# A change to a kernel

A Trainium2 kernel in Tile for eight cores. Each change is traced through the code before it is run; then its result is given, and at the end why.

## The reference

~~~python
import numpy as np
import jax
import jax.numpy as jnp
def _softmax(x, axis=-1):
    return jax.nn.softmax(x, axis=axis)
def _gelu(x):
    return jax.nn.gelu(x, approximate=True)
def _silu(x):
    return jax.nn.silu(x)
def _sigmoid(x):
    return jax.nn.sigmoid(x)
def _layernorm(x, axis=-1, eps=1e-05):
    m = jnp.mean(x, axis=axis, keepdims=True)
    v = jnp.var(x, axis=axis, keepdims=True)
    return (x - m) / jnp.sqrt(v + eps)
def _scatter_add(tgt, idx, src, axis=0):
    return tgt.at[idx].add(src)
def _segment_sum(src, seg, n):
    return jax.ops.segment_sum(src, seg, n)
kernel_name = 'mk_seq_postln_d1_jaxref_r8_cc7ee3'
def setup_float32(seed: int=0):
    np.random.seed(seed)
    _w = jnp.asarray
    def _L0_attn_setup():
        import jax, jax.numpy as jnp
        import numpy as np
        EMBED_DIM = 128
        NUM_HEADS = 16
        HEAD_DIM = EMBED_DIM // NUM_HEADS
        WL_CHANNELS = 16
        BATCH = 1
        SEQ = 128
        KERR = 2.7e-18 * 1000000.0
        SCALE = 1.0 / np.sqrt(HEAD_DIM)
        W_INIT = 0.02
        key = jax.random.key(0)
        ks = jax.random.split(key, 7)
        x = jax.random.normal(ks[0], (BATCH, SEQ, EMBED_DIM), dtype=jnp.float32)
        Wq = jax.random.normal(ks[1], (EMBED_DIM, EMBED_DIM), dtype=jnp.float32) * W_INIT
        Wk = jax.random.normal(ks[2], (EMBED_DIM, EMBED_DIM), dtype=jnp.float32) * W_INIT
        Wv = jax.random.normal(ks[3], (EMBED_DIM, EMBED_DIM), dtype=jnp.float32) * W_INIT
        Wo = jax.random.normal(ks[4], (EMBED_DIM, EMBED_DIM), dtype=jnp.float32) * W_INIT
        bq = jnp.zeros((EMBED_DIM,), jnp.float32)
        bk = jnp.zeros((EMBED_DIM,), jnp.float32)
        bv = jnp.zeros((EMBED_DIM,), jnp.float32)
        bo = jnp.zeros((EMBED_DIM,), jnp.float32)
        phase_modulators = jax.random.normal(ks[5], (WL_CHANNELS, NUM_HEADS), dtype=jnp.float32)
        interference_weights = jnp.ones((WL_CHANNELS,), jnp.float32)
        return {'x': x, 'Wq': Wq, 'bq': bq, 'Wk': Wk, 'bk': bk, 'Wv': Wv, 'bv': bv, 'Wo': Wo, 'bo': bo, 'phase_modulators': phase_modulators, 'interference_weights': interference_weights}
    _L0_attn_in = _L0_attn_setup()
    def _L0_ffn_setup():
        import jax, jax.numpy as jnp
        import numpy as np
        TOP_K = 2
        key = jax.random.key(0)
        ks = jax.random.split(key, 5)
        B, T, D, F, E = (2, 256, 128, 512, 8)
        x = jax.random.normal(ks[0], (B, T, D), dtype=jnp.float32)
        router_w = jax.random.normal(ks[1], (D, E + 1), dtype=jnp.float32) * 0.02
        router_b = jax.random.normal(ks[2], (E + 1,), dtype=jnp.float32) * 0.02
        w1 = jax.random.normal(ks[3], (E, D, F), dtype=jnp.float32) * 0.02
        w2 = jax.random.normal(ks[4], (E, F, D), dtype=jnp.float32) * 0.02
        return {'x': x, 'router_w': router_w, 'router_b': router_b, 'w1': w1, 'w2': w2}
    _L0_ffn_in = _L0_ffn_setup()
    _d = {'L0_attn_x': _L0_attn_in['x'], 'L0_attn_Wq': _L0_attn_in['Wq'], 'L0_attn_bq': _L0_attn_in['bq'], 'L0_attn_Wk': _L0_attn_in['Wk'], 'L0_attn_bk': _L0_attn_in['bk'], 'L0_attn_Wv': _L0_attn_in['Wv'], 'L0_attn_bv': _L0_attn_in['bv'], 'L0_attn_Wo': _L0_attn_in['Wo'], 'L0_attn_bo': _L0_attn_in['bo'], 'L0_attn_phase_modulators': _L0_attn_in['phase_modulators'], 'L0_attn_interference_weights': _L0_attn_in['interference_weights'], 'L0_ffn_router_w': _L0_ffn_in['router_w'], 'L0_ffn_router_b': _L0_ffn_in['router_b'], 'L0_ffn_w1': _L0_ffn_in['w1'], 'L0_ffn_w2': _L0_ffn_in['w2']}
    _x0 = _d['L0_attn_x']
    _d['L0_attn_x'] = jax.random.normal(jax.random.fold_in(jax.random.key(0), 1), (4, 1024, 128), dtype=_x0.dtype)
    del _x0
    return _d
def reference_float32(L0_attn_x, L0_attn_Wq, L0_attn_bq, L0_attn_Wk, L0_attn_bk, L0_attn_Wv, L0_attn_bv, L0_attn_Wo, L0_attn_bo, L0_attn_phase_modulators, L0_attn_interference_weights, L0_ffn_router_w, L0_ffn_router_b, L0_ffn_w1, L0_ffn_w2):
    def _L0_attn_ref(x, Wq, bq, Wk, bk, Wv, bv, Wo, bo, phase_modulators, interference_weights):
        import jax, jax.numpy as jnp
        import numpy as np
        EMBED_DIM = 128
        NUM_HEADS = 16
        HEAD_DIM = EMBED_DIM // NUM_HEADS
        WL_CHANNELS = 16
        BATCH = 1
        SEQ = 128
        KERR = 2.7e-18 * 1000000.0
        SCALE = 1.0 / np.sqrt(HEAD_DIM)
        W_INIT = 0.02
        B, S, E = x.shape
        H, D = (NUM_HEADS, HEAD_DIM)
        def proj(W, b):
            y = jnp.einsum('bse,ef->bsf', x, W) + b
            return y.reshape(B, S, H, D).transpose(0, 2, 1, 3)
        Q = proj(Wq, bq)
        K = proj(Wk, bk)
        V = proj(Wv, bv)
        cos_pm = jnp.cos(phase_modulators)
        def wl_step(acc, wl):
            cpm, iw = wl
            m = cpm[None, :, None, None]
            Qw = Q * m
            Kw = K * m
            scores = jnp.einsum('bhqd,bhkd->bhqk', Qw, Kw) * SCALE
            scores = scores * jnp.cos(KERR * scores * scores)
            attn = jax.nn.softmax(scores, axis=-1)
            out = jnp.einsum('bhqk,bhkd->bhqd', attn, V)
            return (acc + out * iw, None)
        acc0 = jnp.zeros((B, H, S, D), x.dtype)
        acc, _ = jax.lax.scan(wl_step, acc0, (cos_pm, interference_weights))
        combined = acc / WL_CHANNELS
        combined = combined.transpose(0, 2, 1, 3).reshape(B, S, E)
        return jnp.einsum('bse,ef->bsf', combined, Wo) + bo
    def _L0_ffn_ref(x, router_w, router_b, w1, w2):
        import jax, jax.numpy as jnp
        import numpy as np
        TOP_K = 2
        E = w1.shape[0]
        logits = x @ router_w + router_b
        probs = jax.nn.softmax(logits, axis=-1)
        top_v, top_i = jax.lax.top_k(probs, TOP_K)
        gates = jnp.sum(jax.nn.one_hot(top_i, E + 1, dtype=x.dtype) * top_v[..., None], axis=-2)
        h = jax.nn.gelu(jnp.einsum('btd,edf->ebtf', x, w1), approximate=False)
        y = jnp.einsum('ebtf,efd->ebtd', h, w2)
        out = jnp.einsum('bte,ebtd->btd', gates[..., :E], y) + gates[..., E:] * x
        return out
    x = L0_attn_x
    x = _layernorm(x + _L0_attn_ref(x, L0_attn_Wq, L0_attn_bq, L0_attn_Wk, L0_attn_bk, L0_attn_Wv, L0_attn_bv, L0_attn_Wo, L0_attn_bo, L0_attn_phase_modulators, L0_attn_interference_weights), axis=-1)
    x = _layernorm(x + _L0_ffn_ref(x, L0_ffn_router_w, L0_ffn_router_b, L0_ffn_w1, L0_ffn_w2), axis=-1)
    return x
_drawn_inputs = setup_float32
def setup_float32(seed=0):
    import zlib
    import numpy as np
    out = dict(_drawn_inputs(seed))
    spreads = {'L0_attn_bq': (0.0, 0.8),
     'L0_attn_bk': (0.0, 0.8),
     'L0_attn_bv': (0.0, 0.375),
     'L0_attn_bo': (0.0, 0.1),
     'L0_attn_interference_weights': (1.0, 0.6)}
    factors = {'L0_attn_Wq': 8.0,
     'L0_attn_Wk': 8.0,
     'L0_attn_Wv': 8.0,
     'L0_attn_Wo': 2.925,
     'L0_attn_phase_modulators': 8.0,
     'L0_ffn_router_w': 6.429,
     'L0_ffn_router_b': 8.0,
     'L0_ffn_w1': 5.623,
     'L0_ffn_w2': 5.541}
    for name, (base, spread) in spreads.items():
        noise = np.random.default_rng([zlib.crc32(name.encode()), seed]).standard_normal(out[name].shape)
        drawn = base * np.exp(spread * noise) if base else spread * noise
        out[name] = jnp.asarray(drawn.astype(out[name].dtype))
    for name, factor in factors.items():
        out[name] = (out[name] * factor).astype(out[name].dtype)
    return out
def setup_inputs():
    return {k: jnp.asarray(v).astype(jnp.bfloat16) for k, v in setup_float32(0).items()}
def reference(**inputs):
    out = reference_float32(**{k: v.astype(jnp.float32) for k, v in inputs.items()})
    return jax.tree.map(lambda v: v.astype(jnp.bfloat16), out)
~~~

## The kernel

This version passes the check below. Parts that the changes do not touch are left out, as marked.

~~~python
import math
import ml_dtypes
import numpy as np
from concourse import bass, mybir
N_CORES = 8
H, W, D = 16, 16, 8
E_DIM = 128
SEQ, QN = 1024, 512
KT = SEQ // 128
QC = QN // 128
J = 3
NE, F = 8, 512
EPS = 1e-5
LOG2E = 1.0 / math.log(2.0)
T_SCALE = LOG2E / math.sqrt(D) * 256.0
MAGIC = 12582912.0
TWO_PI = 2.0 * math.pi
TWO_PI_HI = 6.28125
PI_HI = 3.140625
KERR = 2.7e-18 * 1000000.0
LIMIT = (100.0 * 256.0 / T_SCALE) ** 2
VS = 32 * H
BF = mybir.dt.bfloat16
F32 = mybir.dt.float32
F32R = mybir.dt.float32r
I16 = mybir.dt.int16
I32 = mybir.dt.int32
ALU = mybir.AluOpType
ACT = mybir.ActivationFunctionType
AX = mybir.AxisListType
NT = 2 * H
AHEAD, SKEW, POOL_END, ACT_END, LATE = 1, 6, 4, 1, 0.2
HALVED = ()
PA_BUFS, UD_BUFS, UP_BUFS, NZ_BUFS, NM_BUFS = 4, 6, 3, 12, 3
GROUPS = ((0, 8), (8, 16), (16, 24), (24, 28), (28, 30), (30, 31), (31, 32))
def grp(T):
    return next(g for g in GROUPS if g[0] <= T < g[1])
def n_chunks(g):
    return 2 if g[1] - g[0] == 8 else 4
def n_kt(k):
    return KT if k[3] < 0 else KT // 2
def plan():
    STEP, DT, LAT = 0.265, 0.02, 0.25
    chans = [(T, (T + k) % 4, i, u) for T in range(NT) for i in range(2) for k in range(4) for u in ((0, 1) if T in HALVED else (-1,))]
    lin = []
    chan_left, mm_left = [16 if T in HALVED else 8 for T in range(NT)], [0] * NT
    ops = []
    free = dict(PE=0.0, ACT=0.2, DVE=1.4, POOL=0.0)
    done = {}
    queue = {g: [] for g in range(4)}
    cur = {g: None for g in range(4)}
    bufs = dict(ACT=PA_BUFS, DVE=UD_BUFS, POOL=UP_BUFS)
    owner, sc_free, rel = {}, [0.0, 0.0], []
    score_n, evac_n, full_prev = 0, 0, False
    norm_q, rb_out, wo_q, wo_cnt = [], [], [], 0
    nz_free, nm_free = NZ_BUFS, NM_BUFS
    pre = dict(PE=[], ACT=[], DVE=[], POOL=[])
    for j in range(J):
        pre["DVE"].append((("vscale", j), 2.3, 4.5 * j, None, False))
    for k, n in enumerate((9, 10, 11, 0, 1, 2, 3, 4, 5, 6, 7, 8)):
        pre["PE"].append((("proj", n), 0.25, 11.6 + 2.6 * k, None, True))
        pre["ACT"].append((("hi", n), 0.5, 0.0, ("proj", n), False))
        if n < 9:
            pre["DVE"].append((("lo", n), 0.66, 0.0, ("hi", n), False))
        else:
            pre["PE"].append((("nrm", n), 0.15, 0.0, ("hi", n), False))
        if k > 6:
            c = k - 7
            pre["PE" if c % 2 else "DVE"].append((("chk", c), 0.5, 0.0, ("chk", c - 1) if c else ("nrm", 11), False))
    nz_done, zc_done, norm_n = 0, 0, 0
    t = 0.0
    def have(key, lat=LAT):
        return key in done and done[key] + lat <= t
    def load(g, dur):
        soon = sum(n_kt(k) * (1.0 if done["tile", k] <= t + dur + 0.3 else LATE) for k in queue[g])
        return soon + (n_kt(cur[g][0]) - cur[g][1] if cur[g] else 0)
    def oldest():
        return min(k[0] for k in chans + lin)
    def pick(on_act, dur):
        if not chans and (on_act or not lin):
            return None
        T0 = oldest()
        cand = [c + (0,) for c in chans[:32] if c[0] <= T0 + AHEAD]
        if not on_act:
            cand = lin + cand
        cand = [k for k in cand if have(("evac", k[0] // 2, 1 if k[3] == 0 else 3), 0.1)]
        if not cand:
            return None
        k = min(cand, key=lambda k: (load(k[1], dur) + SKEW * (k[0] - T0), k))
        T = k[0]
        if k[:4] in chans:
            chans.remove(k[:4])
            chan_left[T] -= 1
            mm_left[T] += n_kt(k) if on_act else J * n_kt(k)
            if not on_act:
                lin.extend(k[:4] + (j,) for j in range(1, J))
        else:
            lin.remove(k)
        return k
    def release_t16(k):
        h = k[0] // 2
        if not any(c[0] // 2 == h for c in chans + lin):
            done["t16", h] = max(free.values())
    def run(eng, dur, op, key=None):
        ops.append((t, len(ops), op))
        free[eng] = t + dur
        if key:
            done[key] = t + dur
    while wo_cnt < NT:
        for r in [r for r in rel if r[0] <= t]:
            rel.remove(r)
            bufs[r[1]] += 1
        for eng in pre:
            if free[eng] <= t and pre[eng]:
                key, dur, t0, dep, sc = pre[eng][0]
                if t >= t0 and (dep is None or have(dep)):
                    ok = [x for x in sc_free if x <= t] if sc else [0]
                    if ok:
                        if sc:
                            sc_free.remove(ok[0])
                        pre[eng].pop(0)
                        run(eng, dur, key, key)
                        if key[0] == "lo" or (key[0] == "hi" and key[1] >= 9):
                            sc_free.append(t + dur + LAT)
                        if eng == "PE":
                            full_prev = True
        if free["ACT"] <= t:
            h, c = divmod(evac_n, 4)
            if nz_done < NT and have(("pv", nz_done)) and nz_free:
                nz_free -= 1
                run("ACT", 0.48, ("nz", nz_done), ("nz", nz_done))
                nz_done += 1
            elif evac_n < 4 * H and have(("score", h, c)):
                run("ACT", 0.905, ("evac", h, c), ("evac", h, c))
                sc_free.append(t + 0.905 + LAT)
                evac_n += 1
            elif bufs["ACT"] and len(chans) > ACT_END:
                k = pick(True, 3.6)
                if k:
                    bufs["ACT"] -= 1
                    owner[k] = "ACT"
                    run("ACT", 3.6 if k[3] < 0 else 1.89, ("aexp", k), ("tile", k))
                    queue[k[1]].append(k)
                    release_t16(k)
        if free["DVE"] <= t:
            a, b = next(g for g in GROUPS if g[0] <= min(zc_done, NT) - 1 < g[1]) if zc_done else (0, 99)
            if zc_done == b and ("recip", a) not in done and have(("zc", b - 1)):
                run("DVE", 2.2 if b - a == 8 else 1.1, ("recip", a), ("recip", a))
                norm_q += list(range(a, b))
            elif rb_out and have(("rb", rb_out[0])) and nm_free:
                T = rb_out.pop(0)
                nm_free -= 1
                nz_free += 1
                run("DVE", 0.67, ("norm", T), ("norm", T))
                sc_free.append(t + 0.67 + LAT)
                wo_q.append(T)
        for eng, dur in (("DVE", 1.2), ("POOL", 3.65)):
            if free[eng] <= t and bufs[eng] and (eng == "DVE" or len(chans) * J + len(lin) > POOL_END):
                k = pick(False, dur)
                if k:
                    bufs[eng] -= 1
                    owner[k] = eng
                    run(eng, dur if k[3] < 0 else 0.535 * dur, ("lexp", k, eng == "POOL"), ("tile", k))
                    queue[k[1]].append(k)
                    release_t16(k)
        if free["PE"] <= t:
            h, c = divmod(score_n, 4)
            sc_ok = [x for x in sc_free if x <= t]
            op = None
            if score_n < 4 * H and sc_ok and (h < 2 or have(("t16", h - 2))) and (h < 4 or have(("lo", 3 * (h // 4) - 1))):
                sc_free.remove(sc_ok[0])
                run("PE", 0.55, ("score", h, c), ("score", h, c))
                score_n += 1
                full_prev = True
            elif zc_done < nz_done and have(("nz", zc_done)) and (zc_done not in [g[0] for g in GROUPS] or zc_done == 0
                                                                 or have(("recip", [g[0] for g in GROUPS if g[1] == zc_done][0]))):
                run("PE", 0.3 if n_chunks(grp(zc_done)) == 2 else 0.6, ("zc", zc_done), ("zc", zc_done))
                zc_done += 1
                full_prev = True
            elif norm_q and sc_ok and have(("recip", grp(norm_q[0])[0])) and (
                    len(rb_out) == 0 and (t - done.get(("norm", norm_q[0] - 1), 0) > 5 or nz_free < 3 or score_n == 4 * H)):
                T = norm_q.pop(0)
                sc_free.remove(sc_ok[0])
                run("PE", 0.3 if n_chunks(grp(T)) == 2 else 0.6, ("rb", T), ("rb", T))
                rb_out.append(T)
                full_prev = True
            elif wo_q and have(("norm", wo_q[0])):
                T = wo_q.pop(0)
                nm_free += 1
                run("PE", 0.4, ("wo", T, wo_cnt == NT - 1))
                wo_cnt += 1
                full_prev = True
            else:
                mms = []
                for g in range(4):
                    if cur[g] is None:
                        ready = sorted((done["tile", k] + LAT, n) for n, k in enumerate(queue[g])
                                       if (k[0] < 2 or have(("nz", k[0] - 2))) and (owner[k] == "ACT" or have(("vscale", k[4]))))
                        ready = [(queue[g][n][0], r, n) for r, n in ready if r <= t]
                        if ready:
                            cur[g] = [queue[g].pop(min(ready)[2]), 0]
                    if cur[g]:
                        k, kt = cur[g]
                        T = k[0]
                        mm_left[T] -= 1
                        mms.append([k, kt + (4 if k[3] == 1 else 0), False, False])
                        if mm_left[T] == 0 and chan_left[T] == 0:
                            done["pv", T] = t + STEP
                        if kt == n_kt(k) - 1:
                            rel.append((t + STEP + LAT, owner[k]))
                            cur[g] = None
                        else:
                            cur[g][1] = kt + 1
                if mms:
                    run("PE", STEP + (0.109 if full_prev else 0.0), ("pv", mms))
                    full_prev = False
        t += DT
        assert t < 2000.0
    ops.sort(key=lambda o: o[:2])
    ends = {}
    for mm in (mm for _, _, op in ops if op[0] == "pv" for mm in op[1]):
        key = mm[0][:2]
        mm[2] = key not in ends
        ends[key] = mm
    for mm in ends.values():
        mm[3] = True
    return [op for _, _, op in ops]
def _tables():
    scales = [float(np.float32(2.0 ** (-j / J)).astype(ml_dtypes.bfloat16)) for j in range(J)]
    shifts = [-math.log2(a) for a in scales]
    p = np.arange(128)
    ident = np.eye(128, dtype=np.float32)
    sel = np.zeros((128, 248), np.float32)
    for s in range(8):
        sel[16 * s + 8, 120 + s] = 1.0
    seliw = np.zeros((128, 2, 128), np.float32)
    for par in range(2):
        for s in range(8):
            w = 4 * (2 * par + s % 2) + s // 2
            seliw[w, par, 16 * s:16 * s + 16] = 1.0 / W
    blk = (p[:, None] // 8 == np.arange(16)[None, :]).astype(np.float32)
    tab = np.concatenate([sel, blk, seliw.reshape(128, -1)], 1)
    r = (p % 32) // 8
    masks = np.stack([-(r == 1).astype(np.float32), -(r == 2).astype(np.float32)], 1)
    return scales, shifts, tab.astype(ml_dtypes.bfloat16), masks, ident
def input_shard_spec():
    return {"L0_attn_x": (("core_a", "core_b"), None, None)}
def kernel(tc, ins, outs):
    nc = tc.nc
    scales, shifts, tab_np, masks_np, ident_np = _tables()
    x = ins["L0_attn_x"]
    out = outs[0]
    ident_d = nc.inline_tensor(ident_np.astype(ml_dtypes.bfloat16))
    tab_d = nc.inline_tensor(tab_np)
    mask_d = nc.inline_tensor(masks_np.astype(np.float32))
    identf_d = nc.inline_tensor(ident_np)
    def row(name):
        return ins[name][:].rearrange("(o n) -> o n", o=1)
    half = nc.sync.partition_id() % 2
    with tc.sbuf_pool(name="const", bufs=1) as cp, \
            tc.psum_pool(name="ps", bufs=1) as pp, \
            tc.sbuf_pool(name="scores", bufs=1) as tp16:
        wp_cm = tc.sbuf_pool(name="work", bufs=1)
        wp = wp_cm.__enter__()
        nz_cm = tc.sbuf_pool(name="norm", bufs=1)
        nzp = nz_cm.__enter__()
        def slot(name):
            return nzp.tile([128, 1024], BF, name=name, tag="nz", bufs=NZ_BUFS)
        xk = slot("xk")[:].rearrange("p (c e) -> p c e", c=KT)
        bpad = slot("bpad")[0:1, :].rearrange("p (n h r d) -> p n h r d", n=2, h=H, r=4)
        raw = slot("raw")
        braw = raw[0:1, 0:384].rearrange("p (n e) -> p n e", n=3)
        iw16 = raw[0:16, 384:385]
        pmb = raw[:, 512:768]
        ident = raw[:, 768:896]
        coef = slot("coef")
        kk, c2 = coef[:, 0:512].bitcast(F32), coef[:, 512:1024].bitcast(F32)
        xkT = slot("xkT")
        wpad = slot("wpad")[:].rearrange("p (n h r d) -> p n h r d", n=2, h=H, r=4)
        hi_ts = slot("hi_t")
        sq_ts = slot("sq")
        misc = slot("misc")
        tab = misc[:, 0:520]
# ... lines 284 to 286 left out
        mask = cp.tile([128, 2], F32, name="mask")
        identf = cp.tile([128, 128], F32, name="identf")
        bo = cp.tile([1, 128], BF, name="bo")
        xq = cp.tile([128, QC, E_DIM], BF, name="xq")
        rw = cp.tile([128, NE + 1], BF, name="rw")
        rb = cp.tile([1, NE + 1], BF, name="rb")
        nc.sync.dma_start(out=xk.rearrange("p (u c) e -> p u (c e)", u=2), in_=x[0].rearrange("(u p c) e -> p u (c e)", u=2, p=128))
        nc.scalar.dma_start(out=pmb, in_=ins["L0_attn_phase_modulators"][:, :].rearrange("w h -> (w h)").partition_broadcast(128))
        nc.sync.dma_start(out=ident, in_=ident_d[:, :])
        nc.scalar.dma_start(out=wraw[:, 0, :], in_=ins["L0_attn_Wq"][:, :])
        nc.sync.dma_start(out=wraw[:, 1, :], in_=ins["L0_attn_Wk"][:, :])
# ... lines 298 to 301 left out
        nc.sync.dma_start(out=braw[:, 2, :], in_=row("L0_attn_bv"))
        nc.sync.dma_start(out=tab, in_=tab_d[:, :])
        nc.sync.dma_start(out=identf[:], in_=identf_d[:, :])
        nc.sync.dma_start(out=iw16, in_=ins["L0_attn_interference_weights"][:].rearrange("(n o) -> n o", o=1))
        nc.sync.dma_start(out=bo[:], in_=row("L0_attn_bo"))
        nc.sync.dma_start(out=xq[:], in_=x[0, bass.ds(half * QN, QN), :].rearrange("(p c) e -> p c e", p=128))
        nc.sync.dma_start(out=rw[:], in_=ins["L0_ffn_router_w"][:, :])
        nc.sync.dma_start(out=rb[:], in_=row("L0_ffn_router_b"))
        woe = cp.tile([128, H, 128], BF, name="woe")
        wo_v = ins["L0_attn_Wo"][:, :].rearrange("(h d) e -> d h e", d=D)
        ENGINES = {mybir.EngineType.PE, mybir.EngineType.Activation, mybir.EngineType.DVE, mybir.EngineType.Pool}
        sel = cp.tile([128, 248], F32R, name="sel")
        selb = cp.tile([128, 16, 128], F32R, name="selb")
        fill = cp.tile([1, 2, 128], BF, name="fill")
        ones = cp.tile([1, 128], BF, name="ones")
        vst = cp.tile([128, J * KT * VS + 16], BF, name="vst")
        cexp = cp.tile([128, W * H], F32, name="cexp")
        cdve = cp.tile([128, W * H], F32, name="cdve")
        hi_n = [0]
        bcol = cp.tile([128, 10], F32, name="bcol")
        mbc = cp.tile([128, 8], F32, name="mbc")
        QT = [cp.tile([128, QN], BF, name=f"QT{i}") for i in range(4)]
        KTt = [cp.tile([128, SEQ], BF, name=f"KT{i}") for i in range(4)]
        projs, his, sqs = {}, {}, {}
        half_pe = nc.tensor.partition_id() % 2
        xq_cols = xkT[:, bass.ds(half_pe * QN, QN)]
        def vblk(j, k0, k1, lo, hi):
            return vst[:, 16 + (j * KT + k0) * VS:16 + (j * KT + k1) * VS].rearrange("p (a m) -> p a m", m=32)[:, :, lo:hi]
        def wblk(n, i):
            return wpad[:, n, 4 * i:4 * i + 4].rearrange("p g r d -> p (g r d)")
        def pad_heads(eng, dst, src, n, h0, h1):
            eng.tensor_copy(dst[:, n, h0:h1], src[:, n, D * h0:D * h1].rearrange("p (h d) -> p h d", d=D).unsqueeze(2).to_broadcast([src.shape[0], h1 - h0, 4, D]))
        def emit_proj(n):
            if n < 9:
                i, m, cc = n // 3 + 1, min(n % 3, 1), max(n % 3 - 1, 0)
                w_ = wblk(m, i)
            else:
                i, m, cc = 0, min(n - 9, 1), max(n - 10, 0)
                w_ = wraw[:, m, :]
            projs[n] = pp.tile([128, 512], F32, name="pj", tag="sc", bufs=2)
            nc.tensor.matmul(projs[n][:], lhsT=w_, rhs=xq_cols if m == 0 else xkT[:, 512 * cc:512 * cc + 512], start=True, stop=True)
        def split_hi(ps, m, i):
            hi_t = (hi_ts if hi_n[0] != 2 else sq_ts)[:, 512 * (hi_n[0] % 2):512 * (hi_n[0] % 2) + 512]
            hi_n[0] += 1
            nc.scalar.activation(hi_t, ps, ACT.Identity, bias=mbc[:, 4 * m + i:4 * m + i + 1], scale=mask[:, m:m + 1])
            return hi_t
        def split_lo(dst, ps, hi_t, m, i):
            nc.vector.scalar_tensor_tensor(dst, ps, bcol[:, 4 * m + i:4 * m + i + 1], hi_t, op0=ALU.add, op1=ALU.add)
        def emit_hi(n):
            if n < 9:
                i, m = n // 3 + 1, min(n % 3, 1)
                his[n] = split_hi(projs[n][:], m, i)
            else:
                m = min(n - 9, 1)
                sqs[n] = sq_ts[:, 512 * (n % 2):512 * (n % 2) + 512]
                nc.scalar.activation(sqs[n], projs[n][:], ACT.Square, bias=bcol[:, 8 + m:9 + m])
        def emit_lo(n):
            i, m, cc = n // 3 + 1, min(n % 3, 1), max(n % 3 - 1, 0)
            dst = QT[i][:] if m == 0 else KTt[i][:, 512 * cc:512 * cc + 512]
            split_lo(dst, projs[n][:], his[n], m, i)
        warm = cp.tile([128, 1024], BF, name="warm")
        def keep_busy(n, tag, bufs, ps=None):
            if ps is None:
                ps = pp.tile([128, 512], F32, name="warmp", tag=tag, bufs=bufs)
            for _ in range(n):
                nc.tensor.matmul(ps[:], lhsT=warm[:, 0:128], rhs=warm[:, bass.ds(half_pe * QN, QN)], start=True, stop=True)
            return ps
        order = tc.manual_schedule(engines=ENGINES)
        order.__enter__()
# ... lines 371 to 376 left out
        for j in range(J):
            nc.gpsimd.memset(vblk(j, 0, KT, 8, 9), scales[j])
        for n in range(2):
            pad_heads(nc.gpsimd, wpad, wraw, n, 4, 16)
        nc.gpsimd.tensor_copy(selb[:].rearrange("p v (s m) -> p (v s) m", m=16), ident.unsqueeze(2).to_broadcast([128, 128, 16]))
        nc.gpsimd.tensor_copy(sel[:], tab[:, 0:248])
        nc.gpsimd.memset(fill[:], 1.0)
        for n in range(2):
            nc.gpsimd.memset(fill[:, n, :].rearrange("p (c r) -> p c r", c=4)[:, :, 0:8 * n + 8], 0.0)
        nc.gpsimd.memset(woe[:], 0.0)
        nc.vector.memset(ones[:], 1.0)
        nc.vector.memset(scratch, 0.0)
        nc.scalar.activation(scratch, scratch, ACT.Sin)
        nc.vector.memset(vst[:, 0:12 * VS].rearrange("p (a m) -> p a m", m=32)[:, :, 0:16], 0.0)
        nc.vector.tensor_scalar(kk, pmb, 1.0 / math.pi, MAGIC, op0=ALU.mult, op1=ALU.add)
        nc.vector.tensor_scalar(kk, kk, MAGIC, None, op0=ALU.subtract)
        nc.vector.scalar_tensor_tensor(c2, kk, -PI_HI, pmb, op0=ALU.mult, op1=ALU.add)
        nc.vector.scalar_tensor_tensor(c2, kk, -(math.pi - PI_HI), c2, op0=ALU.mult, op1=ALU.add)
        nc.vector.tensor_scalar(c2, c2, 3.1415925, -3.1415925, op0=ALU.min, op1=ALU.max)
        for hv in range(2):
            tp = pp.tile([128, 512], BF, name="tp", tag="pv", bufs=2)
            for c in range(4):
                nc.tensor.transpose(tp[:, 128 * c:128 * c + 128], xk[:, 4 * hv + c, :], ident)
            if hv == 1:
                for n in range(2):
# ... lines 402 to 404 left out
        bps = pp.tile([128, 10], F32, name="bps", tag="wo", bufs=1)
# ... lines 406 to 411 left out
        for n in range(2):
            nc.vector.tensor_scalar(mbc[:, 4 * n:4 * n + 4], bcol[:, 4 * n:4 * n + 4], mask[:, n:n + 1], None, op0=ALU.mult)
        nc.scalar.activation(c2, c2, ACT.Sin)
        nc.scalar.activation(scratch, scratch, ACT.Exp)
        blocks, vps = [], []
        for m, cc, tag, bufs in ((0, 0, "zc", 1), (1, 0, "pv", 2), (1, 1, "sc", 2)):
            ps = pp.tile([128, 512], F32, name="pj0", tag=tag, bufs=bufs)
# ... lines 419 to 421 left out
        for hv in range(2):
            ps = pp.tile([128, 512], F32, name="pv0", tag="wo" if hv == 0 else "pv", bufs=1 + hv)
# ... lines 424 to 437 left out
        def emit_vscale(j):
            src = [vps[hv][:].rearrange("p (a d) -> p a d", d=D) for hv in range(2)]
            for hv in range(2):
                nc.vector.tensor_scalar(vblk(j, 4 * hv, 4 * hv + 4, 0, 8), src[hv], scales[j], None, op0=ALU.mult)
            for hv in range(2):
                nc.vector.scalar_tensor_tensor(vblk(j, 4 * hv, 4 * hv + 4, 9, 16), src[hv][:, :, 0:7], scales[j],
                                               vblk(j, 4 * hv, 4 * hv + 4, 0, 7), op0=ALU.mult, op1=ALU.subtract)
        iwc = cp.tile([128, 2], F32, name="iwc")
        flag = cp.tile([1, 1], I32, name="flag")
        chk = {}
        def emit_nrm(n):
            if n == 9:
                chk["np"] = pp.tile([128, KT + QC, H], F32, name="nps", tag="wo", bufs=1)
            for c in range(4):
                nc.tensor.matmul(chk["np"][:, 4 * (n - 9) + c, :], lhsT=sqs[n][:, 128 * c:128 * c + 128], rhs=tab[:, 248:264], start=True, stop=True)
        def emit_chk(k):
# ... lines 454 to 457 left out
            elif k == 1:
                chk["nmp"] = pp.tile([16, 2, 128], F32, name="nmp", tag="wo", bufs=1)
# ... lines 460 to 466 left out
            elif k == 3:
                npt = pp.tile([128, 18], F32, name="npt", tag="wo", bufs=1)
                chk["pt"], chk["iw"] = npt[0:1, 0:16], npt[:, 16:18]
                nc.tensor.transpose(chk["pt"], chk["pr"], identf[0:16, 0:16])
                for par in range(2):
                    nc.tensor.matmul(chk["iw"][:, par:par + 1], lhsT=tab[0:16, 264 + 128 * par:392 + 128 * par], rhs=iw16, start=True, stop=True)
            else:
                nmax = norms[0:1, 35:36]
                nc.vector.tensor_reduce(nmax, chk["pt"], axis=AX.X, op=ALU.max)
                nc.vector.tensor_scalar(flag[:], nmax, LIMIT, None, op0=ALU.is_le)
                nc.vector.tensor_scalar(flag[:], flag[:], -1.0, 1.0, op0=ALU.mult, op1=ALU.add)
                nc.vector.tensor_copy(iwc[:], chk["iw"])
        t16s, scs, tiles, pvs, nzs, zcs, rs, rbps, nms = {}, {}, {}, {}, {}, {}, {}, {}, {}
        pools = {}
        def col_of(T, g, i):
            w, h = 4 * (2 * (T % 2) + i) + g, T // 2
            return slice(w * H + h, w * H + h + 1)
        def part(u):
            return slice(0, KT * QN) if u < 0 else slice(KT * QN // 2 * u, KT * QN // 2 * (u + 1))
        def emit_score(h, c):
            i, g = h // 4, h % 4
            if (h, c) == (1, 0):
                keep_busy(7, "zc", 1)
            if c == 0:
                t16s[h] = tp16.tile([128, SEQ * QN // 128], I16, name="t16", bufs=2)
            ps = scs[h, c] = pp.tile([128, 1024], F32, name="sc", tag="sc", bufs=2)
            for b in range(2):
                kt = 2 * c + b
                nc.tensor.matmul(ps[:, 512 * b:512 * b + 512], lhsT=KTt[i][32 * g:32 * g + 24, 128 * kt:128 * kt + 128],
                                 rhs=QT[i][32 * g:32 * g + 24, :], start=True, stop=True)
        def emit_evac(h, c):
            nc.scalar.activation(t16s[h][:, 1024 * c:1024 * c + 1024], scs[h, c][:], ACT.Copy, scale=T_SCALE)
        def emit_act_exp(key):
            T, g, i, u, j = key
            tiles[key] = pt = wp.tile([128, SEQ * QN // 128], BF, name="pa", bufs=PA_BUFS)
            nc.scalar.activation(pt[:, part(u)], t16s[T // 2][:, part(u)], ACT.Exp, scale=cexp[:, col_of(T, g, i)])
        def emit_lin_exp(key, on_pool):
            T, g, i, u, j = key
            if on_pool:
                ut = wp.tile([128, SEQ * QN // 128], I16, name="up", bufs=UP_BUFS)
            else:
                ut = wp.tile([128, SEQ * QN // 128], I16, name="ud", bufs=UD_BUFS)
            tiles[key] = ut.bitcast(BF)
            (nc.gpsimd if on_pool else nc.vector).tensor_scalar(
                ut[:, part(u)], t16s[T // 2][:, part(u)], cdve[:, col_of(T, g, i)], 16256.0 + 128.0 * shifts[j], op0=ALU.mult, op1=ALU.add)
        def emit_pv(mms):
            if not pvs:
                keep_busy(4, "zc", 1)
            for (T, g, i, u, j), kt, first, last in mms:
                if T not in pvs:
                    pvs[T] = pp.tile([128, QN], F32, name="pv", tag="pv", bufs=2)
                base = (j * KT + kt) * VS + 32 * (T // 2) + (16 if i == 0 else 0)
                nc.tensor.matmul(pvs[T][32 * g:32 * g + 32, :], lhsT=vst[:, base:base + 32],
                                 rhs=tiles[T, g, i, u, j][:, 512 * kt:512 * kt + 512], start=first, stop=last)
        def emit_nz(T):
            nzs[T] = nzp.tile([128, QN], F32R, name="nz", bufs=NZ_BUFS)
            nc.scalar.copy(nzs[T][:], pvs[T][:])
        def emit_zc(T):
            a, b = grp(T)
            n, nch = b - a, n_chunks((a, b))
            cw, rows = QN // nch, 128 // nch
            if T == a:
                zcs[a] = pp.tile([128, cw], F32, name="zc", tag="zc", bufs=1)
                if 8 * n < rows:
                    nc.tensor.matmul(zcs[a][:], lhsT=fill[:, n - 1, :], rhs=ones[:], start=True, stop=False)
            for c in range(nch):
                off = rows * c + 8 * (T - a)
                nc.tensor.matmul(zcs[a][:], lhsT=sel[:, 120 - off:248 - off], rhs=nzs[T][:, cw * c:cw * c + cw],
                                 start=(T == a and c == 0 and 8 * n == rows), stop=(T == b - 1 and c == nch - 1))
        def emit_recip(a):
            if a == GROUPS[-1][0]:
                keep_busy(4, "pv", 2)
            cw = QN // n_chunks(grp(a))
            rs[a] = nzp.tile([128, cw], F32R, name="r", bufs=2)
            with nc.allow_low_precision(reason="float32r holds what the matmul reads"):
                nc.vector.reciprocal(rs[a][:], zcs[a][:])
        def emit_rb(T):
            a, b = grp(T)
            nch = n_chunks((a, b))
            cw, rows = QN // nch, 128 // nch
            rbps[T] = pp.tile([128, QN], F32, name="rbp", tag="sc", bufs=2)
            for c in range(nch):
                nc.tensor.matmul(rbps[T][:, cw * c:cw * c + cw], lhsT=selb[:, rows * c // 8 + T - a, :], rhs=rs[a][:], start=True, stop=True)
        def emit_norm(T):
            if T == NT - 1:
                keep_busy(3, "pv", 2)
            nms[T] = nzp.tile([128, QN], BF, name="nm", bufs=NM_BUFS)
            nc.vector.scalar_tensor_tensor(nms[T][:], nzs[T][:].bitcast(F32), iwc[:, T % 2:T % 2 + 1], rbps[T][:], op0=ALU.mult, op1=ALU.mult)
        def emit_wo(T, last):
            if "wo" not in pools:
                pools["wo"] = pp.tile([128, QC, E_DIM], F32, name="wo", tag="wo", bufs=1)
                for c in range(QC):
                    nc.tensor.matmul(pools["wo"][:, c, :], lhsT=ones[:], rhs=bo[:], start=(c == 0), stop=False)
            wo = pools["wo"]
            for c in range(QC):
                nc.tensor.matmul(wo[:, c, :], lhsT=nms[T][:, 128 * c:128 * c + 128], rhs=woe[:, T // 2, :],
                                 start=False, stop=last and c == QC - 1)
# ... lines 564 to 566 left out
        res = cp.tile([128, QC, E_DIM], F32, name="res")
# ... lines 568 to 570 left out
        w1 = tp16.tile([128, NE, F], BF, name="w1", tag="t16", bufs=2)
        w2 = tp16.tile([128, NE, 4, E_DIM], BF, name="w2", tag="t16", bufs=2)
# ... lines 573 to 579 left out
        with tc.If(unsafe, preferred_fallthrough_block=False):
            with tc.sbuf_pool(name="redo", bufs=1) as fp:
                att = fp.tile([128, H, QC, D], F32, name="att")
                iwr = fp.tile([128, W], BF, name="iwr")
                iwf = fp.tile([128, W], F32, name="iwf")
                wof = fp.tile([128, E_DIM], BF, name="wof")
                bof = fp.tile([128, E_DIM], BF, name="bof")
# ... lines 587 to 596 left out
                with tc.For_i(0, H * QC, 1) as n:
                    qh = fp.tile([24, 128], BF, name="qh")
                    kh = fp.tile([24, SEQ], BF, name="kh")
                    nc.sync.dma_start(out=qh[:], in_=qd[bass.ds(n * 32, 24), :])
                    nc.sync.dma_start(out=kh[:], in_=kd[bass.ds((n // QC) * 32, 24), :])
                    acc = fp.tile([128, SEQ], F32, name="facc")
                    s0 = fp.tile([128, SEQ], F32, name="fs0")
                    sps = pp.tile([128, 1024], F32, name="fsc", tag="sc", bufs=2)
# ... lines 605 to 608 left out
                    with tc.For_i(0, W, 1) as w:
                        s_ = fp.tile([128, SEQ], F32, name="fs")
                        z_ = fp.tile([128, SEQ], F32, name="fz")
                        n_ = fp.tile([128, SEQ], F32, name="fn")
                        cw = fp.tile([128, 1], F32, name="fcw")
                        nmx_ = fp.tile([128, 1], F32, name="fm")
                        sm_ = fp.tile([128, 1], F32, name="fsum")
# ... lines 616 to 633 left out
                    op_ = pp.tile([128, D], F32, name="fo", tag="zc", bufs=1)
                    pt_ = fp.tile([128, SEQ], BF, name="fp")
                    for hv in range(2):
                        tps = pp.tile([128, 512], F32, name="ft", tag="pv", bufs=2)
# ... lines 638 to 644 left out
                tps = pp.tile([128, 512], F32, name="ft2", tag="pv", bufs=2)
                fat = fp.tile([128, 512], BF, name="fat")
                attc = fp.tile([128, QC, E_DIM], F32, name="attc")
# ... lines 648 to 651 left out
                rps = pp.tile([128, QC, E_DIM], F32, name="fr", tag="zc", bufs=1)
# ... lines 653 to 656 left out
        with tc.sbuf_pool(name="tail", bufs=1, reuse_waits="tile") as wp:
            st = wp.tile([128, 2, QC, 6], F32, name="st")
            mv = wp.tile([128, 2, QC, 2], F32, name="mv")
            std = wp.tile([128, 2, QC], F32, name="std")
            rstd = wp.tile([128, 2, QC], F32, name="rstd")
            mhalf = wp.tile([128, QC], F32, name="mhalf")
            epst = wp.tile([128, 1], F32, name="epst")
            dummy = wp.tile([1, 1], F32, name="dummy")
            x1 = wp.tile([128, QC, E_DIM], F32, name="x1")
            x1T = wp.tile([128, QN], BF, name="x1T")
            x1L = wp.tile([128, QN], BF, name="x1L")
            pr = wp.tile([128, QC, NE + 1], F32, name="pr")
            den = wp.tile([128, QC, NE + 1], F32, name="den")
            sm = wp.tile([128, QC], F32, name="sm")
            top = wp.tile([128, QC, 8], F32, name="top")
            lgs = wp.tile([128, QC, NE + 1], F32, name="lgs")
            rest = wp.tile([128, QC, NE + 1], F32, name="rest")
            gate = wp.tile([128, QC, NE + 1], F32, name="gate")
            gx = wp.tile([128, QC], F32, name="gx")
            acc = wp.tile([128, QC, E_DIM], F32, name="acc")
            mine = wp.tile([128, 2, 2 * E_DIM], BF, name="mine")
            every = wp.tile([128, 2, N_CORES, 2 * E_DIM], BF, name="every")
            hps, hts, yps = {}, {}, {}
            def layernorm(n, dst, src, c0, c1, on_pool=False):
                for c in range(c0, c1):
                    nc.vector.bn_stats(st[:, n, c, :], src[:, c, :])
# ... lines 683 to 692 left out
            def touch(func):
                nc.scalar.activation(dummy[:], dummy[:], func)
            def transposes(v):
                tps = pp.tile([128, 256], F32, name="tpf", tag="pv", bufs=2)
                for c in range(2):
                    nc.tensor.transpose(tps[:, 128 * c:128 * c + 128], x1[:, 2 * v + c, :], identf[:])
                nc.scalar.copy(x1T[:, 256 * v:256 * v + 256], tps[:])
                nc.vector.tensor_tensor(x1L[:, 256 * v:256 * v + 256], tps[:], x1T[:, 256 * v:256 * v + 256], op=ALU.subtract)
            def ffn_up(v, e):
                hps[v, e] = pp.tile([128, 1024], F32, name="hp", tag="sc", bufs=2)
                for f in range(4):
                    nc.tensor.matmul(hps[v, e][:, 256 * f:256 * f + 256], lhsT=w1[:, e, 128 * f:128 * f + 128], rhs=x1T[:, 256 * v:256 * v + 256], start=True, stop=True)
            def ffn_gelu(v, e):
                hts[v, e] = wp.tile([128, 4, 256], BF, name="hT", bufs=4)
                nc.scalar.activation(hts[v, e][:].rearrange("p f n -> p (f n)"), hps[v, e][:], ACT.Gelu)
            def ffn_down(v, e):
                yps[v, e] = pp.tile([128, 2, E_DIM], F32, name="yp", tag=("pv", "pv", "wo")[e % 3], bufs=(2, 2, 1)[e % 3])
                for c in range(2):
                    for f in range(4):
                        nc.tensor.matmul(yps[v, e][:, c, :], lhsT=hts[v, e][:, f, 128 * c:128 * c + 128], rhs=w2[:, e, f, :], start=(f == 0), stop=(f == 3))
            def ffn_acc(v, e):
                for c in range(2 * v, 2 * v + 2):
                    nc.vector.scalar_tensor_tensor(acc[:, c, :], yps[v, e][:, c - 2 * v, :], gate[:, c, e:e + 1], acc[:, c, :], op0=ALU.mult, op1=ALU.add)
            def wide(t):
                return t.unsqueeze(2).to_broadcast([128, QC, NE + 1])
            with tc.manual_schedule(engines={mybir.EngineType.PE, mybir.EngineType.Activation, mybir.EngineType.DVE}):
# ... lines 719 to 722 left out
                lg = pp.tile([128, QC, NE + 1], F32, name="lg", tag="zc", bufs=1)
# ... lines 724 to 777 left out
~~~

## The check

Each version is built for the chip and then run in the instruction-level simulator with its race detector on. The run must end, and the outputs must be finite and agree with the reference within bounds. A version can fail by a data race, a semaphore race, a deadlock, NaN or inf, wrong values, a read of memory that it has not written, or a refusal by the build. The simulator fills memory that was never written with NaN and refuses most reads of bytes that still belong to an earlier tile. Tile gives a tile its slot at its first write; tiles of one tag take their slots in the order in which the code first writes them, while other ready work may be reordered; a deadlock over slots is found when the kernel is built.

## Change 1, to the kernel above

~~~diff
--- before.py
+++ after.py
@@ -30,7 +30,7 @@
 AX = mybir.AxisListType
 NT = 2 * H
 AHEAD, SKEW, POOL_END, ACT_END, LATE = 1, 6, 4, 1, 0.2
-HALVED = ()
+HALVED = (31,)
 PA_BUFS, UD_BUFS, UP_BUFS, NZ_BUFS, NM_BUFS = 4, 6, 3, 12, 3
 GROUPS = ((0, 8), (8, 16), (16, 24), (24, 28), (28, 30), (30, 31), (31, 32))
 def grp(T):
@@ -49,7 +49,7 @@
     done = {}
     queue = {g: [] for g in range(4)}
     cur = {g: None for g in range(4)}
-    bufs = dict(ACT=PA_BUFS, DVE=UD_BUFS, POOL=UP_BUFS)
+    bufs = dict(ACT=list(range(PA_BUFS)), DVE=list(range(UD_BUFS)), POOL=list(range(UP_BUFS)))
     owner, sc_free, rel = {}, [0.0, 0.0], []
     score_n, evac_n, full_prev = 0, 0, False
     norm_q, rb_out, wo_q, wo_cnt = [], [], [], 0
@@ -109,7 +109,7 @@
     while wo_cnt < NT:
         for r in [r for r in rel if r[0] <= t]:
             rel.remove(r)
-            bufs[r[1]] += 1
+            bufs[r[1][0]].append(r[1][1])
         for eng in pre:
             if free[eng] <= t and pre[eng]:
                 key, dur, t0, dep, sc = pre[eng][0]
@@ -137,9 +137,8 @@
             elif bufs["ACT"] and len(chans) > ACT_END:
                 k = pick(True, 3.6)
                 if k:
-                    bufs["ACT"] -= 1
-                    owner[k] = "ACT"
-                    run("ACT", 3.6 if k[3] < 0 else 1.89, ("aexp", k), ("tile", k))
+                    owner[k] = ("ACT", bufs["ACT"].pop(0))
+                    run("ACT", 3.6 if k[3] < 0 else 1.89, ("aexp", k, owner[k][1]), ("tile", k))
                     queue[k[1]].append(k)
                     release_t16(k)
         if free["DVE"] <= t:
@@ -158,9 +157,8 @@
             if free[eng] <= t and bufs[eng] and (eng == "DVE" or len(chans) * J + len(lin) > POOL_END):
                 k = pick(False, dur)
                 if k:
-                    bufs[eng] -= 1
-                    owner[k] = eng
-                    run(eng, dur if k[3] < 0 else 0.535 * dur, ("lexp", k, eng == "POOL"), ("tile", k))
+                    owner[k] = (eng, bufs[eng].pop(0))
+                    run(eng, dur if k[3] < 0 else 0.535 * dur, ("lexp", k, owner[k][1], eng == "POOL"), ("tile", k))
                     queue[k[1]].append(k)
                     release_t16(k)
         if free["PE"] <= t:
@@ -195,7 +193,7 @@
                 for g in range(4):
                     if cur[g] is None:
                         ready = sorted((done["tile", k] + LAT, n) for n, k in enumerate(queue[g])
-                                       if (k[0] < 2 or have(("nz", k[0] - 2))) and (owner[k] == "ACT" or have(("vscale", k[4]))))
+                                       if (k[0] < 2 or have(("nz", k[0] - 2))) and (owner[k][0] == "ACT" or have(("vscale", k[4]))))
                         ready = [(queue[g][n][0], r, n) for r, n in ready if r <= t]
                         if ready:
                             cur[g] = [queue[g].pop(min(ready)[2]), 0]
@@ -496,16 +494,15 @@
                                  rhs=QT[i][32 * g:32 * g + 24, :], start=True, stop=True)
         def emit_evac(h, c):
             nc.scalar.activation(t16s[h][:, 1024 * c:1024 * c + 1024], scs[h, c][:], ACT.Copy, scale=T_SCALE)
-        def emit_act_exp(key):
+        expo = {(n, k): wp.tile([128, SEQ * QN // 128], dt, name=f"{n}{k}")
+                for n, dt, cnt in (("pa", BF, PA_BUFS), ("ud", I16, UD_BUFS), ("up", I16, UP_BUFS)) for k in range(cnt)}
+        def emit_act_exp(key, slot):
             T, g, i, u, j = key
-            tiles[key] = pt = wp.tile([128, SEQ * QN // 128], BF, name="pa", bufs=PA_BUFS)
+            tiles[key] = pt = expo["pa", slot]
             nc.scalar.activation(pt[:, part(u)], t16s[T // 2][:, part(u)], ACT.Exp, scale=cexp[:, col_of(T, g, i)])
-        def emit_lin_exp(key, on_pool):
+        def emit_lin_exp(key, slot, on_pool):
             T, g, i, u, j = key
-            if on_pool:
-                ut = wp.tile([128, SEQ * QN // 128], I16, name="up", bufs=UP_BUFS)
-            else:
-                ut = wp.tile([128, SEQ * QN // 128], I16, name="ud", bufs=UD_BUFS)
+            ut = expo["up" if on_pool else "ud", slot]
             tiles[key] = ut.bitcast(BF)
             (nc.gpsimd if on_pool else nc.vector).tensor_scalar(
                 ut[:, part(u)], t16s[T // 2][:, part(u)], cdve[:, col_of(T, g, i)], 16256.0 + 128.0 * shifts[j], op0=ALU.mult, op1=ALU.add)
~~~

### Trace

1. The diff, hunk by hunk.
 - `HALVED = (31,)`: channels of T=31 split into u=0 and u=1. There are 16 entries of 4 key tiles each, not 8 of 8.
 - `bufs` becomes lists of slot numbers (ACT 0..3, DVE 0..5, POOL 0..2).
 - `rel` handling: a slot number is appended back instead of a count raised.
 - The ACT pick: `owner[k]` becomes (engine, slot), and the op becomes `("aexp", k, slot)`.
 - The DVE/POOL pick: the same, with `("lexp", k, slot, on_pool)`.
 - The PV ready test: `owner[k][0] == "ACT"`.
 - The emitters: 13 fixed SBUF tiles in `expo` (pa0..3, ud0..5, up0..2) replace rotating tiles of tags pa, ud and up. No PSUM tag changes.

2. Counts for T=31. `chan_left` is 16, and 2 (i) × 4 (k) × 2 (u) = 16 entries. `n_kt` gives 4 for u≥0. An ACT pick adds 4 to `mm_left[31]` and a linear pick adds 12; PV takes one away per matmul. `kt == n_kt(k) - 1` is reached at kt=3. So `done["pv", 31]` is set when both counts reach zero, and the planner ends as before.

3. Halves: who writes what PV reads? `part(0)` is 0..2047 and `part(1)` is 2048..4095. PV uses `kt + (4 if k[3] == 1 else 0)`, hence 0..3 for u=0 and 4..7 for u=1, and reads `512 * kt`. For u=0 the last column is 512·3+511 = 2047; for u=1 the first is 2048. Each half lies inside its own write. The input half u=0 needs evacuations c=0,1 (1024 columns each), and `pick` demands `("evac", h, 1)`; u=1 demands c=3. No unwritten byte is read.

4. Slot reuse. A key's last PV at time t appends `(t + STEP + LAT, owner[k])`, and only then does the slot return to its list. `ops` is sorted by time, so every PV read of a slot precedes its next write in program order. Example: pa0 is taken first, then pa1..pa3; a fifth ACT tile takes whichever slot returned first, even if that is pa2. Does the overwrite wait for PE? Both accesses go through the same tile, whose access history yields the wait. The `ut.bitcast(BF)` view already needed that tracking for its read after write. Each of pa, ud and up is written by one engine alone (ACT, DVE, POOL), and each old write is consumed by PE before the next. No race is found.

5. Could fixed tiles deadlock? Each has its own name. `QT` is built the same way in a bufs=1 pool with names `QT{i}` and all four are live together, so names separate tags. Every tile gets its slot once and never rotates. Remaining waits run from later to earlier ops of one program order, so these tiles form no cycle. Out-of-order release, which half-length tiles encourage, is exactly what numbered slots handle.

6. Space and operand legality. 4+6+3 = 13 tiles of 8 KiB are 104 KiB before and after. Sliced writes of 2048 I16 or BF columns from SBUF are legal on DVE, POOL and ACT; no GPSIMD operand is in PSUM. The dispatch of the ops sits in left-out lines that the diff does not alter; the tuple order matches `(key, slot)` and `(key, slot, on_pool)`.

7. PSUM flags. `ends` is keyed by `(T, g)`, so exactly one start occurs per T and quadrant, even with four half-keys there. The Trainium skill states that clearing goes by bank × 32-partition quadrant, so the first half's start does not disturb other g. Later halves accumulate. The flags hold.

8. Rotating tags elsewhere when timings at the end move: `r` has 2 buffers. `recip(31)` would reuse the slot of group (28, 30), so `rb(28)` and `rb(29)` matter. `zc(30)` needs `recip(28)`, `zc(31)` needs `recip(30)`, and `rb` is unpaced once `score_n == 4 * H`. Tile 30's PV takes several µs, time enough for two rb/norm pairs. For `pv`, `keep_busy(4, "pv", 2)` comes after zc(31), hence after nz(30) and nz(31). No new wait cycle is visible.

9. Do two halves of one channel carry the same weight? ACT writes `exp(x)` once and PV multiplies by the j=0 block of `vst`, scale 1. The linear path writes three tiles with `16256.0 + 128.0 * shifts[j]`, and `vst` scales each by `scales[j]`; since shift = -log2(scale), each contributes about exp(x), so the sum is about 3·exp(x), times the mean excess of the linear mantissa (about 1.06). A whole channel on one path cancels that factor in numerator over denominator. With halves, `pick` chooses (31, g, i, 0) and (31, g, i, 1) independently, and nothing ties them to one engine class.

10. Does a mixed channel occur? ACT takes entries of T=31 while `len(chans) > ACT_END`. A half costs ACT 1.89 and DVE three times about 0.64, so the two consume halves at like rates, with POOL beside them. `load(g)` steers the next pick to another g, so partners often fall to different engines. A few of the 8 channels are probably mixed; `Exp` has no bias, and `cexp` only scales the argument, so no printed line equalises the factor.

11. Size of that error. With half shares p and 1-p, the mix gives p/(p+3.1(1-p)); at p=0.5 this is 0.24. The channel's output moves by about 0.25 times the difference of two half means. With V near 1.9 and scores of spread up to about 4, that is roughly 0.2 to 0.5. Suppose 3 or 4 of 16 wavelengths of one head (h=15) are mixed: the combined error is about 0.05. Through 8 rows of Wo at 0.0585, it becomes about 0.01 in a stream of unit scale.

12. What the error meets next. `x + attention` is normalised to unit scale, so the outputs move by about 1% rms, with larger tails on queries whose softmax is peaked. That is above bf16 rounding, yet only one head in 16 and half its wavelengths are touched. The bounds of the check are not printed, so step 11 does not settle the verdict alone. Values stay finite, since the denominator stays positive.

13. Weighing. No race, hang, unwritten read or refusal follows from the printed lines; partly left out are `emit_chk` and `layernorm`, neither altered. The riskiest new access is the overwrite of a fixed `expo` tile, closed by the release tuple `(t + STEP + LAT, owner[k])` and the tile's access history. The one real defect is the unequal weight of mixed halves in T=31, about 1% at the output, which more likely stays inside bf16-level bounds than not. The forecast is a pass, with wrong values the main alternative.

Verdict before the run: it passes the check (chance of passing: 60 in 100).

### Result

The version gave wrong values.

~~~text
AssertionError: relative error 3.911670e-02 > 2e-2
assert 0.03911669875421194 < 0.02
~~~

## Trying a fix

Step 9 names the fault. The error 0.0391 against 2e-2 fits channels of T=31 whose halves differ: one ACT tile through the j=0 block, against J=3 linear tiles. `pick` must keep both u on one side, exactly equal in weight, without an approximate correction factor.

~~~diff
--- before.py
+++ after.py
@@ -52,4 +52,5 @@
     bufs = dict(ACT=list(range(PA_BUFS)), DVE=list(range(UD_BUFS)), POOL=list(range(UP_BUFS)))
     owner, sc_free, rel = {}, [0.0, 0.0], []
+    side = {}
     score_n, evac_n, full_prev = 0, 0, False
     norm_q, rb_out, wo_q, wo_cnt = [], [], [], 0
@@ -84,5 +85,5 @@
         if not on_act:
             cand = lin + cand
-        cand = [k for k in cand if have(("evac", k[0] // 2, 1 if k[3] == 0 else 3), 0.1)]
+        cand = [k for k in cand if have(("evac", k[0] // 2, 1 if k[3] == 0 else 3), 0.1) and side.get(k[:3], on_act) == on_act]
         if not cand:
             return None
@@ -91,4 +92,5 @@
         if k[:4] in chans:
             chans.remove(k[:4])
+            side[k[:3]] = on_act
             chan_left[T] -= 1
             mm_left[T] += n_kt(k) if on_act else J * n_kt(k)
@@ -135,5 +137,5 @@
                 sc_free.append(t + 0.905 + LAT)
                 evac_n += 1
-            elif bufs["ACT"] and len(chans) > ACT_END:
+            elif bufs["ACT"] and (len(chans) > ACT_END or any(side.get(c[:3]) for c in chans)):
                 k = pick(True, 3.6)
                 if k:
~~~

The first half picked fixes ACT or linear for its partner, so the factor cancels between numerator and denominator. DVE and POOL stay interchangeable. The new filter could strand a last half bound to ACT behind `len(chans) > ACT_END`; the added `any` lets ACT take it, so the planner ends. The schedule of T=31 shifts, with a small risk over slots. The remaining doubt is whether a second source of error adds to 0.0391. Chance of passing: 87 in 100.

The patched version passed the check.

The pass bears out the cause: with both halves of a channel on one side, the error falls within the bound. The patch cures the fault and keeps the split of T=31; it was not run on a chip. It gives up the free choice of side for the second half, and the `ACT_END` limit for a half whose partner went to ACT. The `any` term was not tested alone.

## Why change 1 failed

Softmax lets a constant factor cancel only where numerator and denominator carry it alike for every key. The denominator comes from the `vst` column set by `memset(vblk(j, 0, KT, 8, 9), scales[j])`, so it follows the path of each tile. With `HALVED = ()` one entry held all keys of a channel and could not be divided between the paths. The rule is arithmetic in the code, so a chip would give the same wrong weights (not run).

The trace in hindsight. Steps 9 and 10 reached the cause: "no printed line equalises the factor". Steps 11 to 13 threw it away. Step 12 said "The bounds of the check are not printed" and step 13 wagered that an error "about 1% at the output" fits; the run gave 3.9%.

Step 11's V and score spread follow from the factors in the setup, but its count of mixed channels is only supposed, and it left out that `interference_weights` are drawn as exp(0.6·noise), so wavelengths weigh unequally. A factor of about 3 between the keys of one row is a structural error in softmax, not rounding; that should have decided for a failure without an estimate of the output.

Step 9 also called 1.06 the mean excess of the linear mantissa; that is its maximum, and the mean is about 1.04, so the 3.1 in step 11 is the right factor. The slip is small.

Step 4's reading of slot reuse stands: the patched version keeps the numbered slots and passed. The trace named no second fault, and the run showed none.

To carry over. When a change lets two ways of computing the exponential share one softmax row, compare the total weight each gives to the same score, constant factors included; a factor that cancelled per row no longer does. A mismatch of that size should be forecast as wrong values.
